# A change to a kernel

A Trainium2 kernel in Tile. Each change is traced through the code before it is run; then its result is given, and at the end why.

## The inputs

From the reference program:

~~~python
kernel_name = 'mk_xattn_ffn_d2_seqx_r8_87b434'
~~~

The reference program's inputs, by name, type and shape:

~~~text
x: float32 [32, 64, 512]
ctx_4096: float32 [32, 64, 512]
L0_xattn_Wq: float32 [512, 4096]
L0_xattn_bq: float32 [4096]
L0_xattn_Wkv: float32 [512, 2048]
L0_xattn_bkv: float32 [2048]
L0_xattn_Wo: float32 [4096, 512]
L0_xattn_bo: float32 [512]
L0_ffn_gate_w: float32 [512, 8]
L0_ffn_up_w: float32 [512, 1024]
L0_ffn_down_w: float32 [1024, 512]
L0_ffn_fc1_w: float32 [512, 256]
L0_ffn_fc2_w: float32 [256, 512]
L0_ffn_expert_w: float32 [256, 256]
L0_ffn_ln_gamma: float32 [512]
L0_ffn_ln_beta: float32 [512]
L1_xattn_wq: float32 [512, 512]
L1_xattn_wk: float32 [128, 512]
L1_xattn_wv: float32 [128, 512]
L1_xattn_wo: float32 [512, 512]
L1_xattn_ln_w: float32 [512]
L1_ffn_W_gate: float32 [512, 8]
L1_ffn_b_gate: float32 [8]
L1_ffn_W_e: float32 [8, 512, 512]
L1_ffn_b_e: float32 [8, 512]
~~~

## The kernel

This version passes the check below.

~~~python
import math
from contextlib import ExitStack
import concourse.bass as bass
import concourse.tile as tile
from concourse import mybir
from concourse.masks import make_identity
from concourse._compat import with_exitstack
F32 = mybir.dt.float32
AF = mybir.ActivationFunctionType
ALU = mybir.AluOpType
AX = mybir.AxisListType
PSUM = bass.MemoryType.PSUM
P = 128
T = 2048
HID = 512
KT = HID // P
CH = 512
NC = T // CH
TT = CH // P
NG = 8
NE = 8
EPS = 1e-5
@with_exitstack
def layers(ctx: ExitStack, tc: tile.TileContext, a: dict, out: bass.AP):
    nc = tc.nc
    const = ctx.enter_context(tc.tile_pool(name="const", bufs=1))
    xpool = ctx.enter_context(tc.tile_pool(name="xres", bufs=1))
    fpool = ctx.enter_context(tc.tile_pool(name="featT", bufs=NC))
    wpool = ctx.enter_context(tc.tile_pool(name="weights", bufs=2))
    work = ctx.enter_context(tc.tile_pool(name="work", bufs=2))
    small = ctx.enter_context(tc.tile_pool(name="small", bufs=4))
    psum = ctx.enter_context(tc.tile_pool(name="psum", bufs=2, space=PSUM))
    def t8(name):
        return work.tile([P, 4, 512], F32, tag="t8", name=name, bufs=4)
    def t4(name):
        return work.tile([P, 2, 512], F32, tag="t4", name=name, bufs=4)
    def t2(name):
        return work.tile([P, 512], F32, tag="t2", name=name, bufs=5)
    def ps_mm(name):
        return psum.tile([P, 512], F32, tag="mm", name=name, bufs=4)
    def ps_sc(name):
        return psum.tile([P, 512], F32, tag="sc", name=name, bufs=2)
    def ps_tr(name):
        return psum.tile([P, 512], F32, tag="tr", name=name, bufs=2)
    def accumulate(ps, pairs):
        for i, (lhsT, rhs) in enumerate(pairs):
            nc.tensor.matmul(ps, lhsT, rhs, start=(i == 0), stop=(i == len(pairs) - 1))
    def slot(name):
        return wpool.tile([P, 5120], F32, tag="w", name=name)
    def rows(ap):
        return ap.rearrange("(k p) n -> p k n", p=P)
    def part(w, at, k, n):
        return w[:, at : at + k * n].rearrange("p (k n) -> p k n", k=k)
    def load_attn0(g):
        w = slot(f"w_a{g}")
        wq, wk = part(w, 0, KT, 512), part(w, 2048, KT, P)
        wv, wo = part(w, 2560, KT, P), part(w, 3072, 4, HID)
        nc.sync.dma_start(wk, rows(a["Wkv"][:, g * P : (g + 1) * P]))
        nc.sync.dma_start(wq, rows(a["Wq"][:, g * 512 : (g + 1) * 512]))
        nc.sync.dma_start(wv, rows(a["Wkv"][:, (NG + g) * P : (NG + g + 1) * P]))
        nc.sync.dma_start(wo, rows(a["Wo"][g * 512 : (g + 1) * 512, :]))
        return wq, wk, wv, wo
    def load_up():
        w = slot("w_up")
        up, fc1 = part(w, 0, KT, 1024), part(w, 4096, KT, 256)
        nc.sync.dma_start(up, rows(a["up_w"]))
        nc.sync.dma_start(fc1, rows(a["fc1_w"]))
        return up, fc1
    def load_down():
        w = slot("w_down")
        down, fc2 = part(w, 0, 8, HID), part(w, 4096, 2, HID)
        nc.sync.dma_start(down, rows(a["down_w"]))
        nc.sync.dma_start(fc2, rows(a["fc2_w"]))
        return down, fc2
    def load_attn1():
        w = slot("w_b")
        wq, wk = part(w, 0, KT, HID), part(w, 2048, KT, P)
        wv, wo = part(w, 2560, KT, P), part(w, 3072, 4, HID)
        nc.sync.dma_start(wk, rows(a["wk1"]))
        nc.sync.dma_start(wq, rows(a["wq1"]))
        nc.sync.dma_start(wv, rows(a["wv1"]))
        nc.sync.dma_start(wo, rows(a["wo1"]))
        return wq, wk, wv, wo
    def load_experts(e):
        w = slot(f"w_e{e}")
        res = []
        for i in range(2):
            we = part(w, i * 2048, KT, HID)
            be = w[:, 4096 + i * 512 : 4096 + (i + 1) * 512]
            nc.sync.dma_start(we, rows(a["W_e"][e + i]))
            nc.sync.dma_start(be, a["b_e"][e + i : e + i + 1, :].broadcast_to([P, HID]))
            res.append((we, be))
        return res
    xs, ctxT = [], []
    for c in range(NC):
        for t in range(TT):
            i = c * TT + t
            x = xpool.tile([P, HID], F32, tag=f"x{i}", name=f"x{i}")
            nc.sync.dma_start(x, a["x"][i * P : (i + 1) * P, :])
            xs.append(x)
        if c == 0:
            w_next = load_attn0(0)
        ct = xpool.tile([P, KT, CH], F32, tag=f"ctx{c}", name=f"ctx{c}")
        nc.sync.dma_start(ct, rows(a["ctxT"][:, c * CH : (c + 1) * CH]))
        ctxT.append(ct)
    def constant(name, shape, src):
        t = const.tile(shape, F32, tag=name, name=name)
        nc.gpsimd.dma_start(t, src)
        return t
    ident = const.tile([P, P], F32, tag="ident", name="ident")
    make_identity(nc, ident)
    bq = constant("bq", [P, 32], a["bqT"])
    bkv = constant("bkv", [P, 16], a["bkvT"])
    bo = constant("bo", [P, HID], a["bo"].broadcast_to([P, HID]))
    gate0 = constant("gate0", [P, KT, NE], rows(a["gate_w"]))
    expert_w = constant("expert_w", [P, 2, 256], rows(a["expert_w"]))
    gamma = constant("gamma", [P, HID], a["gamma"].broadcast_to([P, HID]))
    beta = constant("beta", [P, HID], a["beta"].broadcast_to([P, HID]))
    ln_w = constant("ln_w", [P, KT], a["ln_wT"])
    gate1 = constant("gate1", [P, KT, NE], rows(a["W_gate"]))
    b_gate = constant("b_gate", [P, NE], a["b_gate"].broadcast_to([P, NE]))
    head_mask = const.tile([P, NG], F32, tag="head_mask", name="head_mask")
    nc.gpsimd.memset(head_mask, 1.0)
    nc.gpsimd.affine_select(
        out=head_mask, in_=head_mask, compare_op=ALU.is_ge, fill=0.0,
        base=0, pattern=[[-16, NG]], channel_multiplier=1,
    )
    nc.gpsimd.affine_select(
        out=head_mask, in_=head_mask, compare_op=ALU.is_ge, fill=0.0,
        base=15, pattern=[[16, NG]], channel_multiplier=-1,
    )
    half_mask = const.tile([P, 2], F32, tag="half_mask", name="half_mask")
    nc.gpsimd.memset(half_mask, 0.0)
    nc.gpsimd.memset(half_mask[0:64, 0:1], 1.0)
    nc.gpsimd.memset(half_mask[64:128, 1:2], 1.0)
    earlier = const.tile([P, NE, NE], F32, tag="earlier", name="earlier")
    nc.gpsimd.memset(earlier, 1.0)
    nc.gpsimd.affine_select(
        out=earlier, in_=earlier, compare_op=ALU.is_gt, fill=0.0,
        base=0, pattern=[[1, NE], [-1, NE]], channel_multiplier=0,
    )
    def inv_sqrt(v, name):
        s = small.tile([P, TT], F32, tag="sqrt", name=f"sq_{name}")
        nc.scalar.activation(s, v, AF.Sqrt)
        y = small.tile([P, TT], F32, tag="rsqrt", name=f"rs_{name}")
        nc.vector.reciprocal(y, s)
        u = small.tile([P, TT], F32, tag="newton", name=f"nw_{name}")
        nc.vector.tensor_tensor(u, v, y, ALU.mult)
        nc.vector.tensor_tensor(u, u, y, ALU.mult)
        nc.vector.tensor_scalar(u, u, -0.5, 1.5, ALU.mult, ALU.add)
        nc.vector.tensor_tensor(y, y, u, ALU.mult)
        return y
    def row_stats(tiles, name):
        mv = small.tile([P, TT, 2], F32, tag="mv", name=f"mv_{name}")
        for t, x in enumerate(tiles):
            st = small.tile([P, 6], F32, tag="bnst", name=f"st_{name}_{t}")
            nc.vector.bn_stats(st, x)
            nc.vector.bn_aggr(mv[:, t, :], st)
        v = small.tile([P, TT], F32, tag="var", name=f"v_{name}")
        nc.vector.tensor_scalar(v, mv[:, :, 1], EPS, None, ALU.add)
        return mv, inv_sqrt(v, name)
    def normalized_T(c, name, rms_w=None):
        tiles = xs[c * TT : (c + 1) * TT]
        mv, rstd = row_stats(tiles, name)
        if rms_w is not None:
            ms = small.tile([P, TT], F32, tag="ms", name=f"ms_{name}")
            nc.vector.tensor_tensor(ms, mv[:, :, 1], rstd, ALU.mult)
            nc.vector.tensor_tensor(ms, ms, rstd, ALU.mult)
            nc.vector.tensor_scalar(ms, ms, EPS, None, ALU.add)
            r = inv_sqrt(ms, f"{name}r")
            nc.vector.tensor_tensor(rstd, rstd, r, ALU.mult)
        res = fpool.tile([P, KT, CH], F32, tag="featT", name=f"fT_{name}")
        for t, x in enumerate(tiles):
            h = t2(f"h_{name}_{t}")
            nc.vector.tensor_scalar(
                h, x, mv[:, t, 0:1], rstd[:, t : t + 1], ALU.subtract, ALU.mult
            )
            pt = ps_tr(f"pt_{name}_{t}").rearrange("p (k n) -> p k n", k=KT)
            for k in range(KT):
                nc.tensor.transpose(pt[:, k, :], h[:, k * P : (k + 1) * P], ident)
            dst = res[:, :, t * P : (t + 1) * P]
            if rms_w is None:
                nc.scalar.copy(dst, pt)
            else:
                nc.vector.tensor_tensor(
                    dst, pt, rms_w[:, :, None].broadcast_to([P, KT, P]), ALU.mult
                )
        return res
    def softmax(dst, ps, scale, name):
        d3 = dst.rearrange("p (g m) -> p g m", g=8)
        p3 = ps.rearrange("p (g m) -> p g m", g=8)
        mx = small.tile([P, 8], F32, tag="mx", name=f"mx_{name}")
        nc.vector.tensor_reduce(mx, p3, AX.X, ALU.max)
        nc.vector.tensor_tensor(d3, p3, mx[:, :, None].broadcast_to([P, 8, 64]), ALU.subtract)
        nc.scalar.activation(dst, dst, AF.Exp, scale=scale)
        sm = small.tile([P, 8], F32, tag="sm", name=f"sm_{name}")
        nc.vector.tensor_reduce(sm, d3, AX.X, ALU.add)
        rs = small.tile([P, 8], F32, tag="rs", name=f"rs_{name}")
        nc.vector.reciprocal(rs, sm)
        nc.vector.tensor_tensor(d3, d3, rs[:, :, None].broadcast_to([P, 8, 64]), ALU.mult)
    def q_heads(qT, h):
        v = qT.rearrange("p a (b n) -> p (a b) n", n=P)
        return v[:, (h // 2) * 8 : (h // 2) * 8 + 8, (h % 2) * 64 : (h % 2) * 64 + 64]
    def q_pair(qT, p, b):
        return qT.rearrange("p a (b n) -> p (a b) n", n=P)[:, p * 8 + b, :]
    def add_to_x(i, ps):
        nc.vector.tensor_tensor(xs[i], ps, xs[i], ALU.add)
    hT = []
    for c in range(NC):
        hT.append(normalized_T(c, f"a{c}"))
        for t in range(TT):
            x = xs[c * TT + t]
            nc.gpsimd.tensor_tensor(x, x, bo, ALU.add)
    def attn0_scores(g, c, w):
        wq, wk, wv, _ = w
        n = f"a{g}_{c}"
        pk = ps_mm(f"pk_{n}")
        accumulate(pk, [(wk[:, k, :], ctxT[c][:, k, :]) for k in range(KT)])
        kT = t2(f"kT_{n}")
        nc.scalar.activation(kT, pk, AF.Identity, bias=bkv[:, g : g + 1])
        qT = t8(f"qT_{n}")
        for h in range(4):
            pq = ps_mm(f"pq_{n}_{h}")
            accumulate(
                pq, [(wq[:, k, h * P : (h + 1) * P], hT[c][:, k, :]) for k in range(KT)]
            )
            nc.scalar.activation(
                q_heads(qT, h), pq.rearrange("p (b q) -> p b q", q=64),
                AF.Identity, bias=bq[:, 4 * g + h : 4 * g + h + 1],
            )
        pv = ps_mm(f"pv_{n}")
        for t in range(TT):
            s = slice(t * P, (t + 1) * P)
            accumulate(pv[:, s], [(ctxT[c][:, k, s], wv[:, k, :]) for k in range(KT)])
        v = t2(f"v_{n}")
        nc.vector.tensor_copy(v, pv)
        at = t4(f"at_{n}")
        for p in range(2):
            sc = ps_sc(f"sc_{n}_{p}")
            for b in range(8):
                s = slice(b * 64, (b + 1) * 64)
                nc.tensor.matmul(
                    sc[:, s], q_pair(qT, p, b), kT[:, s], start=True, stop=True
                )
            softmax(at[:, p, :], sc, 1.0 / math.sqrt(128), f"{n}_{p}")
        return v, at
    def attn0_out(g, c, w, v, at):
        wo = w[3]
        n = f"o{g}_{c}"
        atT = work.tile([P, TT, 2, P], F32, tag="t4", name=f"atT_{n}", bufs=4)
        for p in range(2):
            pt = ps_tr(f"pt_{n}_{p}").rearrange("p (t n) -> p t n", t=TT)
            for t in range(TT):
                nc.tensor.transpose(pt[:, t, :], at[:, p, t * P : (t + 1) * P], ident)
            nc.scalar.copy(atT[:, :, p, :], pt)
        oT = t8(f"oT_{n}")
        o5 = oT.rearrange("p h (t r q) -> p h t r q", t=TT, r=2)
        for u in range(2):
            po = [ps_mm(f"po_{n}_{u}_{r}") for r in range(2)]
            for i in range(2):
                t = 2 * u + i
                for r in range(2):
                    rr = slice(64 * r, 64 * r + 64)
                    nc.tensor.matmul(
                        po[r][:, i * 256 : (i + 1) * 256],
                        v[rr, t * P : (t + 1) * P],
                        atT[rr, t, :, :],
                        start=True,
                        stop=True,
                    )
            for r in range(2):
                p4 = po[r].rearrange("p (t h q) -> p t h q", t=2, h=4)
                for i in range(2):
                    nc.vector.tensor_scalar(
                        o5[:, :, 2 * u + i, r, :], p4[:, i, :, :],
                        bkv[:, NG + g : NG + g + 1], None, ALU.add,
                    )
        for t in range(TT):
            pp = ps_mm(f"pp_{n}_{t}")
            accumulate(
                pp, [(oT[:, h, t * P : (t + 1) * P], wo[:, h, :]) for h in range(4)]
            )
            add_to_x(c * TT + t, pp)
    pending = None
    for g in range(NG):
        w = w_next
        if g + 1 < NG:
            w_next = load_attn0(g + 1)
        for c in range(NC):
            scored = attn0_scores(g, c, w)
            if pending is not None:
                attn0_out(*pending)
            pending = (g, c, w, *scored)
    up, fc1 = load_up()
    attn0_out(*pending)
    down, fc2 = load_down()
    for c in range(NC):
        n = f"f{c}"
        fT = normalized_T(c, n)
        lg = ps_tr(f"lg_{n}")
        for t in range(TT):
            accumulate(
                lg[:, t * NE : (t + 1) * NE],
                [(fT[:, k, t * P : (t + 1) * P], gate0[:, k, :]) for k in range(KT)],
            )
        logits = small.tile([P, TT, NE], F32, tag="lg", name=f"lgs_{n}")
        nc.vector.tensor_copy(
            logits, lg[:, : TT * NE].rearrange("p (t e) -> p t e", t=TT)
        )
        top = small.tile([P, TT, NE], F32, tag="top", name=f"top_{n}")
        for t in range(TT):
            nc.vector.max(top[:, t, :], logits[:, t, :])
        rw = small.tile([P, TT], F32, tag="rw", name=f"rw_{n}")
        nc.vector.tensor_tensor(rw, top[:, :, 0], top[:, :, 1], ALU.add)
        xl = t4(f"xl_{n}")
        for m in range(2):
            pl = ps_mm(f"pl_{n}_{m}")
            accumulate(
                pl, [(fc1[:, k, m * P : (m + 1) * P], fT[:, k, :]) for k in range(KT)]
            )
            nc.scalar.copy(xl[:, m, :], pl)
        hs = [t8(f"hs_{n}_{i}") for i in range(2)]
        for i in range(8):
            ph = ps_mm(f"ph_{n}_{i}")
            accumulate(
                ph, [(up[:, k, i * P : (i + 1) * P], fT[:, k, :]) for k in range(KT)]
            )
            r = t2(f"r_{n}_{i}")
            nc.scalar.activation(r, ph, AF.Relu)
            nc.gpsimd.tensor_tensor(hs[i // 4][:, i % 4, :], r, r, ALU.mult)
        eo = t4(f"eo_{n}")
        for m in range(2):
            pe = ps_mm(f"pe_{n}_{m}")
            accumulate(
                pe, [(expert_w[:, l, m * P : (m + 1) * P], xl[:, l, :]) for l in range(2)]
            )
            nc.scalar.copy(eo[:, m, :], pe)
        s8 = t8(f"s_{n}")
        for t in range(TT):
            s = slice(t * P, (t + 1) * P)
            pr = ps_sc(f"pr_{n}_{t}")
            accumulate(pr, [(eo[:, l, s], fc2[:, l, :]) for l in range(2)])
            rt = t2(f"rt_{n}_{t}")
            nc.scalar.activation(rt, pr, AF.Copy, scale=rw[:, t : t + 1])
            pd = ps_mm(f"pd_{n}_{t}")
            accumulate(pd, [(hs[i // 4][:, i % 4, s], down[:, i, :]) for i in range(8)])
            nc.vector.tensor_tensor(s8[:, t, :], pd, rt, ALU.add)
        mv, rstd = row_stats([s8[:, t, :] for t in range(TT)], f"{n}o")
        for t in range(TT):
            y = s8[:, t, :]
            nc.vector.tensor_scalar(
                y, y, mv[:, t, 0:1], rstd[:, t : t + 1], ALU.subtract, ALU.mult
            )
            nc.gpsimd.tensor_tensor(y, y, gamma, ALU.mult)
            nc.gpsimd.tensor_tensor(y, y, beta, ALU.add)
            x = xs[c * TT + t]
            nc.gpsimd.tensor_tensor(x, x, y, ALU.add)
        if c == NC - 1:
            wq1, wk1, wv1, wo1 = load_attn1()
            experts = {0: load_experts(0)}
    def attn1_project(c):
        n = f"b{c}"
        rT = normalized_T(c, n, ln_w)
        pk = ps_mm(f"pk_{n}")
        accumulate(pk, [(wk1[:, k, :], ctxT[c][:, k, :]) for k in range(KT)])
        kT = t2(f"kT_{n}")
        nc.scalar.copy(kT, pk)
        vb = t8(f"vb_{n}").rearrange("p b (i n) -> p (b i) n", n=P)
        for u in range(2):
            pv = ps_mm(f"pv_{n}_{u}")
            for i in range(4):
                b = 4 * u + i
                for r in range(2):
                    accumulate(
                        pv[64 * r : 64 * r + 64, i * P : (i + 1) * P],
                        [
                            (ctxT[c][:, k, b * 64 : (b + 1) * 64], wv1[:, k, :])
                            for k in range(KT)
                        ],
                    )
            nc.vector.tensor_tensor(
                vb[:, 4 * u : 4 * u + 4, :].rearrange("p b (g h d) -> p (b g) h d", h=2, d=16),
                pv.rearrange("p (b h d) -> p b h d", h=2, d=16),
                half_mask[:, None, :, None].broadcast_to([P, 16, 2, 16]),
                ALU.mult,
            )
        qT = t8(f"qT_{n}")
        for j in range(4):
            pq = ps_mm(f"pq_{n}_{j}")
            accumulate(
                pq, [(wq1[:, k, j * P : (j + 1) * P], rT[:, k, :]) for k in range(KT)]
            )
            nc.scalar.copy(q_heads(qT, j), pq.rearrange("p (b q) -> p b q", q=64))
        oT = t8(f"oT_{n}")
        return kT, vb, qT, oT
    def attn1_scores(c, b, proj):
        kT, _, qT, _ = proj
        n = f"b{c}_{b}"
        s = slice(b * 64, (b + 1) * 64)
        kb = t2(f"kb_{n}")
        nc.gpsimd.tensor_tensor(
            kb.rearrange("p (g m) -> p g m", g=NG),
            kT[:, None, s].broadcast_to([P, NG, 64]),
            head_mask[:, :, None].broadcast_to([P, NG, 64]),
            ALU.mult,
        )
        at = t4(f"at_{n}")
        for p in range(2):
            sc = ps_sc(f"sc_{n}_{p}")
            nc.tensor.matmul(sc, q_pair(qT, p, b), kb, start=True, stop=True)
            softmax(at[:, p, :], sc, 0.25, f"{n}_{p}")
        return at
    def attn1_out(c, b, proj, at):
        _, vb, _, oT = proj
        n = f"v{c}_{b}"
        atT = work.tile([P, 4, 2, P], F32, tag="t4", name=f"atT_{n}", bufs=4)
        for p in range(2):
            pt = ps_tr(f"pt_{n}_{p}").rearrange("p (t n) -> p t n", t=4)
            for i in range(4):
                nc.tensor.transpose(pt[:, i, :], at[:, p, i * P : (i + 1) * P], ident)
            nc.scalar.copy(atT[:, :, p, :], pt)
        po = ps_mm(f"po_{n}")
        for i in range(4):
            nc.tensor.matmul(
                po[32 * i : 32 * i + 32, :256],
                vb[:, b, 32 * i : 32 * i + 32],
                atT[:, i, :, :],
                start=True,
                stop=True,
                tile_position=(0, 32 * i),
            )
        nc.vector.tensor_copy(
            oT[:, :, b * 64 : (b + 1) * 64],
            po[:, :256].rearrange("p (j q) -> p j q", j=4),
        )
        if b % 2 == 1:
            t = b // 2
            pp = ps_mm(f"pp_{n}")
            accumulate(
                pp, [(oT[:, j, t * P : (t + 1) * P], wo1[:, j, :]) for j in range(4)]
            )
            add_to_x(c * TT + t, pp)
    pending = None
    for c in range(NC):
        proj = attn1_project(c)
        for b in range(8):
            at = attn1_scores(c, b, proj)
            if pending is not None:
                attn1_out(*pending)
            pending = (c, b, proj, at)
    attn1_out(*pending)
    gT, keep = [], []
    for c in range(NC):
        n = f"e{c}"
        fT = normalized_T(c, n)
        gT.append(fT)
        lg = ps_tr(f"lg_{n}")
        for t in range(TT):
            accumulate(
                lg[:, t * NE : (t + 1) * NE],
                [(fT[:, k, t * P : (t + 1) * P], gate1[:, k, :]) for k in range(KT)],
            )
        logits = small.tile([P, TT, NE], F32, tag="lg", name=f"lgs_{n}")
        nc.vector.tensor_tensor(
            logits,
            lg[:, : TT * NE].rearrange("p (t e) -> p t e", t=TT),
            b_gate[:, None, :].broadcast_to([P, TT, NE]),
            ALU.add,
        )
        rank = small.tile([P, TT, NE], F32, tag="rank", name=f"rank_{n}")
        half = small.tile([P, TT, NE], F32, tag="keep", name=f"keep_{n}")
        for t in range(TT):
            other = logits[:, t, None, :].broadcast_to([P, NE, NE])
            own = logits[:, t, :, None].broadcast_to([P, NE, NE])
            same = small.tile([P, NE, NE], F32, tag="same", name=f"same_{n}_{t}", bufs=2)
            nc.vector.tensor_tensor(same, other, own, ALU.is_equal)
            nc.vector.tensor_tensor(same, same, earlier, ALU.mult)
            over = small.tile([P, NE, NE], F32, tag="over", name=f"over_{n}_{t}", bufs=2)
            nc.vector.tensor_tensor(over, other, own, ALU.is_gt)
            nc.vector.tensor_tensor(over, over, same, ALU.add)
            nc.vector.tensor_reduce(rank[:, t, :], over, AX.X, ALU.add)
        nc.vector.tensor_scalar(half, rank, 1.5, 0.5, ALU.is_lt, ALU.mult)
        keep.append(half)
    for e in range(NE):
        if e % 2 == 0 and e + 2 < NE:
            experts[e + 2] = load_experts(e + 2)
        we, be = experts[e - e % 2][e % 2]
        for i in range(NC * TT):
            c, t = divmod(i, TT)
            n = f"y{e}_{i}"
            py = ps_mm(f"p{n}")
            accumulate(
                py, [(gT[c][:, k, t * P : (t + 1) * P], we[:, k, :]) for k in range(KT)]
            )
            y = t2(n)
            nc.vector.tensor_tensor(y, py, be, ALU.add)
            nc.scalar.activation(y, y, AF.Relu, scale=keep[c][:, t, e : e + 1])
            nc.gpsimd.tensor_tensor(xs[i], xs[i], y, ALU.add)
            if e == NE - 1:
                nc.sync.dma_start(out[i * P : (i + 1) * P, :], xs[i])
def kernel(
    x, ctx_4096, L0_xattn_Wq, L0_xattn_bq, L0_xattn_Wkv, L0_xattn_bkv, L0_xattn_Wo,
    L0_xattn_bo, L0_ffn_gate_w, L0_ffn_up_w, L0_ffn_down_w, L0_ffn_fc1_w, L0_ffn_fc2_w,
    L0_ffn_expert_w, L0_ffn_ln_gamma, L0_ffn_ln_beta, L1_xattn_wq, L1_xattn_wk, L1_xattn_wv,
    L1_xattn_wo, L1_xattn_ln_w, L1_ffn_W_gate, L1_ffn_b_gate, L1_ffn_W_e, L1_ffn_b_e,
):
    import numpy as np
    import concourse.bacc as bacc
    from concourse.bass_utils import run_bass_kernel_spmd
    laid = {
        "x": x.reshape(T, HID),
        "ctxT": ctx_4096.reshape(T, HID).T,
        "Wq": L0_xattn_Wq,
        "bqT": L0_xattn_bq.reshape(32, P).T,
        "Wkv": L0_xattn_Wkv,
        "bkvT": L0_xattn_bkv.reshape(16, P).T,
        "Wo": L0_xattn_Wo,
        "bo": L0_xattn_bo.reshape(1, HID),
        "gate_w": L0_ffn_gate_w,
        "up_w": L0_ffn_up_w,
        "down_w": L0_ffn_down_w,
        "fc1_w": L0_ffn_fc1_w,
        "fc2_w": L0_ffn_fc2_w,
        "expert_w": L0_ffn_expert_w,
        "gamma": L0_ffn_ln_gamma.reshape(1, HID),
        "beta": L0_ffn_ln_beta.reshape(1, HID),
        "wq1": L1_xattn_wq.reshape(NG, 4, 16, HID).transpose(3, 1, 0, 2).reshape(HID, HID),
        "wk1": L1_xattn_wk.T,
        "wv1": L1_xattn_wv.T,
        "wo1": L1_xattn_wo.reshape(HID, NG, 4, 16).transpose(2, 1, 3, 0).reshape(HID, HID),
        "ln_wT": L1_xattn_ln_w.reshape(KT, P).T,
        "W_gate": L1_ffn_W_gate,
        "b_gate": L1_ffn_b_gate.reshape(1, NE),
        "W_e": L1_ffn_W_e,
        "b_e": L1_ffn_b_e,
    }
    nc = bacc.Bacc("TRN2", target_bir_lowering=False, num_devices=1)
    arrays, aps = {}, {}
    for name, v in laid.items():
        v = np.ascontiguousarray(v)
        arrays[f"in_{name}"] = v
        aps[name] = nc.dram_tensor(
            f"in_{name}", v.shape, mybir.dt.from_np(v.dtype), kind="ExternalInput"
        ).ap()
    out = nc.dram_tensor("out_0", (T, HID), F32, kind="ExternalOutput").ap()
    with tile.TileContext(nc) as tc:
        layers(tc, aps, out)
    r = run_bass_kernel_spmd(nc, [arrays], core_ids=[0])
    return r.results[0]["out_0"].reshape(x.shape)
~~~

## The check

Each version is built for the chip and then run in the instruction-level simulator with its race detector on. The run must end, and the outputs must be finite and agree with the reference within bounds. A version can fail by a data race, a semaphore race, a deadlock, NaN or inf, wrong values, a read of memory that it has not written, or a refusal by the build. The simulator fills memory that was never written with NaN and refuses most reads of bytes that still belong to an earlier tile. Tile gives a tile its slot at its first write; tiles of one tag take their slots in the order in which the code first writes them, while other ready work may be reordered; a deadlock over slots is found when the kernel is built.

## Change 1, to the kernel above

~~~diff
--- before.py
+++ after.py
@@ -6,6 +6,7 @@
 from concourse.masks import make_identity
 from concourse._compat import with_exitstack
 F32 = mybir.dt.float32
+I32 = mybir.dt.int32
 AF = mybir.ActivationFunctionType
 ALU = mybir.AluOpType
 AX = mybir.AxisListType
@@ -25,11 +26,12 @@
     nc = tc.nc
     const = ctx.enter_context(tc.tile_pool(name="const", bufs=1))
     xpool = ctx.enter_context(tc.tile_pool(name="xres", bufs=1))
-    fpool = ctx.enter_context(tc.tile_pool(name="featT", bufs=NC))
     wpool = ctx.enter_context(tc.tile_pool(name="weights", bufs=2))
     work = ctx.enter_context(tc.tile_pool(name="work", bufs=2))
     small = ctx.enter_context(tc.tile_pool(name="small", bufs=4))
     psum = ctx.enter_context(tc.tile_pool(name="psum", bufs=2, space=PSUM))
+    dram = ctx.enter_context(tc.tile_pool(name="dram", bufs=1, space=bass.MemoryType.DRAM))
+    arena = xpool.tile([P, NE, KT, HID], F32, tag="arena", name="arena")
     def t8(name):
         return work.tile([P, 4, 512], F32, tag="t8", name=name, bufs=4)
     def t4(name):
@@ -73,24 +75,20 @@
         nc.sync.dma_start(fc2, rows(a["fc2_w"]))
         return down, fc2
     def load_attn1():
-        w = slot("w_b")
-        wq, wk = part(w, 0, KT, HID), part(w, 2048, KT, P)
-        wv, wo = part(w, 2560, KT, P), part(w, 3072, 4, HID)
+        w, u = slot("w_b"), slot("w_bk")
+        wq, wo = part(w, 0, KT, HID), part(w, 2048, 4, HID)
+        vb = u[:, 0:4096].rearrange("p (b n) -> p b n", n=P)
+        kT = [w[:, 4096:4608], w[:, 4608:5120], u[:, 4096:4608], u[:, 4608:5120]]
+        wkv = t4("w_kv")
+        wk, wv = (wkv[:, i, :].rearrange("p (k n) -> p k n", k=KT) for i in range(2))
         nc.sync.dma_start(wk, rows(a["wk1"]))
+        nc.sync.dma_start(wv, rows(a["wv1"]))
         nc.sync.dma_start(wq, rows(a["wq1"]))
-        nc.sync.dma_start(wv, rows(a["wv1"]))
         nc.sync.dma_start(wo, rows(a["wo1"]))
-        return wq, wk, wv, wo
-    def load_experts(e):
-        w = slot(f"w_e{e}")
-        res = []
-        for i in range(2):
-            we = part(w, i * 2048, KT, HID)
-            be = w[:, 4096 + i * 512 : 4096 + (i + 1) * 512]
-            nc.sync.dma_start(we, rows(a["W_e"][e + i]))
-            nc.sync.dma_start(be, a["b_e"][e + i : e + i + 1, :].broadcast_to([P, HID]))
-            res.append((we, be))
-        return res
+        return wq, wk, wv, wo, kT, vb
+    def load_experts():
+        for e in range(NE):
+            nc.sync.dma_start(arena[:, e], rows(a["W_e"][e]))
     xs, ctxT = [], []
     for c in range(NC):
         for t in range(TT):
@@ -100,7 +98,7 @@
             xs.append(x)
         if c == 0:
             w_next = load_attn0(0)
-        ct = xpool.tile([P, KT, CH], F32, tag=f"ctx{c}", name=f"ctx{c}")
+        ct = arena[:, NC + c]
         nc.sync.dma_start(ct, rows(a["ctxT"][:, c * CH : (c + 1) * CH]))
         ctxT.append(ct)
     def constant(name, shape, src):
@@ -113,9 +111,6 @@
     bkv = constant("bkv", [P, 16], a["bkvT"])
     bo = constant("bo", [P, HID], a["bo"].broadcast_to([P, HID]))
     gate0 = constant("gate0", [P, KT, NE], rows(a["gate_w"]))
-    expert_w = constant("expert_w", [P, 2, 256], rows(a["expert_w"]))
-    gamma = constant("gamma", [P, HID], a["gamma"].broadcast_to([P, HID]))
-    beta = constant("beta", [P, HID], a["beta"].broadcast_to([P, HID]))
     ln_w = constant("ln_w", [P, KT], a["ln_wT"])
     gate1 = constant("gate1", [P, KT, NE], rows(a["W_gate"]))
     b_gate = constant("b_gate", [P, NE], a["b_gate"].broadcast_to([P, NE]))
@@ -139,6 +134,31 @@
         out=earlier, in_=earlier, compare_op=ALU.is_gt, fill=0.0,
         base=0, pattern=[[1, NE], [-1, NE]], channel_multiplier=0,
     )
+    before = const.tile([P, P], F32, tag="before", name="before")
+    nc.gpsimd.memset(before, 1.0)
+    nc.gpsimd.affine_select(
+        out=before, in_=before, compare_op=ALU.is_gt, fill=0.0,
+        base=0, pattern=[[1, P]], channel_multiplier=-1,
+    )
+    ones = const.tile([P, P], F32, tag="ones", name="ones")
+    nc.gpsimd.memset(ones, 1.0)
+    steps = const.tile([P, 32], F32, tag="steps", name="steps")
+    nc.gpsimd.iota(
+        steps, pattern=[[1, 32]], base=0, channel_multiplier=0,
+        allow_small_or_imprecise_dtypes=True,
+    )
+    GT = T // 2
+    NL = GT // P
+    NT = 2 * GT // P + NE - 1
+    xg = [dram.tile([NT * P, HID], F32, name=f"xg{i}") for i in range(2)]
+    yg = [dram.tile([NT * P, HID], F32, name=f"yg{i}") for i in range(2)]
+    zero = t2("zero")
+    nc.gpsimd.memset(zero, 0.0)
+    for i in range(2):
+        nc.sync.dma_start(
+            xg[i].rearrange("(m p) n -> p m n", p=P),
+            zero[:, None, :].broadcast_to([P, NT, HID]),
+        )
     def inv_sqrt(v, name):
         s = small.tile([P, TT], F32, tag="sqrt", name=f"sq_{name}")
         nc.scalar.activation(s, v, AF.Sqrt)
@@ -159,7 +179,7 @@
         v = small.tile([P, TT], F32, tag="var", name=f"v_{name}")
         nc.vector.tensor_scalar(v, mv[:, :, 1], EPS, None, ALU.add)
         return mv, inv_sqrt(v, name)
-    def normalized_T(c, name, rms_w=None):
+    def normalized_T(c, name, rms_w=None, res=None, rows_=None):
         tiles = xs[c * TT : (c + 1) * TT]
         mv, rstd = row_stats(tiles, name)
         if rms_w is not None:
@@ -169,9 +189,10 @@
             nc.vector.tensor_scalar(ms, ms, EPS, None, ALU.add)
             r = inv_sqrt(ms, f"{name}r")
             nc.vector.tensor_tensor(rstd, rstd, r, ALU.mult)
-        res = fpool.tile([P, KT, CH], F32, tag="featT", name=f"fT_{name}")
+        if res is None:
+            res = t8(f"fT_{name}")
         for t, x in enumerate(tiles):
-            h = t2(f"h_{name}_{t}")
+            h = t2(f"h_{name}_{t}") if rows_ is None else rows_[:, t, :]
             nc.vector.tensor_scalar(
                 h, x, mv[:, t, 0:1], rstd[:, t : t + 1], ALU.subtract, ALU.mult
             )
@@ -207,7 +228,7 @@
         nc.vector.tensor_tensor(xs[i], ps, xs[i], ALU.add)
     hT = []
     for c in range(NC):
-        hT.append(normalized_T(c, f"a{c}"))
+        hT.append(normalized_T(c, f"a{c}", res=arena[:, c]))
         for t in range(TT):
             x = xs[c * TT + t]
             nc.gpsimd.tensor_tensor(x, x, bo, ALU.add)
@@ -291,6 +312,11 @@
             if pending is not None:
                 attn0_out(*pending)
             pending = (g, c, w, *scored)
+    expert_w = arena[:, 0, 0, :].rearrange("p (k n) -> p k n", k=2)
+    gamma, beta = arena[:, 0, 1, :], arena[:, 0, 2, :]
+    nc.sync.dma_start(expert_w, rows(a["expert_w"]))
+    nc.sync.dma_start(gamma, a["gamma"].broadcast_to([P, HID]))
+    nc.sync.dma_start(beta, a["beta"].broadcast_to([P, HID]))
     up, fc1 = load_up()
     attn0_out(*pending)
     down, fc2 = load_down()
@@ -356,16 +382,12 @@
             x = xs[c * TT + t]
             nc.gpsimd.tensor_tensor(x, x, y, ALU.add)
         if c == NC - 1:
-            wq1, wk1, wv1, wo1 = load_attn1()
-            experts = {0: load_experts(0)}
-    def attn1_project(c):
-        n = f"b{c}"
-        rT = normalized_T(c, n, ln_w)
+            wq1, wk1, wv1, wo1, kT1, vb1 = load_attn1()
+    def attn1_keys(c):
+        n = f"k{c}"
         pk = ps_mm(f"pk_{n}")
         accumulate(pk, [(wk1[:, k, :], ctxT[c][:, k, :]) for k in range(KT)])
-        kT = t2(f"kT_{n}")
-        nc.scalar.copy(kT, pk)
-        vb = t8(f"vb_{n}").rearrange("p b (i n) -> p (b i) n", n=P)
+        nc.scalar.copy(kT1[c], pk)
         for u in range(2):
             pv = ps_mm(f"pv_{n}_{u}")
             for i in range(4):
@@ -378,12 +400,16 @@
                             for k in range(KT)
                         ],
                     )
+            b = 8 * c + 4 * u
             nc.vector.tensor_tensor(
-                vb[:, 4 * u : 4 * u + 4, :].rearrange("p b (g h d) -> p (b g) h d", h=2, d=16),
+                vb1[:, b : b + 4, :].rearrange("p b (g h d) -> p (b g) h d", h=2, d=16),
                 pv.rearrange("p (b h d) -> p b h d", h=2, d=16),
                 half_mask[:, None, :, None].broadcast_to([P, 16, 2, 16]),
                 ALU.mult,
             )
+    def attn1_queries(c):
+        n = f"b{c}"
+        rT = normalized_T(c, n, ln_w)
         qT = t8(f"qT_{n}")
         for j in range(4):
             pq = ps_mm(f"pq_{n}_{j}")
@@ -391,16 +417,14 @@
                 pq, [(wq1[:, k, j * P : (j + 1) * P], rT[:, k, :]) for k in range(KT)]
             )
             nc.scalar.copy(q_heads(qT, j), pq.rearrange("p (b q) -> p b q", q=64))
-        oT = t8(f"oT_{n}")
-        return kT, vb, qT, oT
-    def attn1_scores(c, b, proj):
-        kT, _, qT, _ = proj
+        return qT
+    def attn1_scores(c, b, qT):
         n = f"b{c}_{b}"
         s = slice(b * 64, (b + 1) * 64)
         kb = t2(f"kb_{n}")
         nc.gpsimd.tensor_tensor(
             kb.rearrange("p (g m) -> p g m", g=NG),
-            kT[:, None, s].broadcast_to([P, NG, 64]),
+            kT1[c][:, None, s].broadcast_to([P, NG, 64]),
             head_mask[:, :, None].broadcast_to([P, NG, 64]),
             ALU.mult,
         )
@@ -410,8 +434,8 @@
             nc.tensor.matmul(sc, q_pair(qT, p, b), kb, start=True, stop=True)
             softmax(at[:, p, :], sc, 0.25, f"{n}_{p}")
         return at
-    def attn1_out(c, b, proj, at):
-        _, vb, _, oT = proj
+    pair = {}
+    def attn1_out(c, b, at):
         n = f"v{c}_{b}"
         atT = work.tile([P, 4, 2, P], F32, tag="t4", name=f"atT_{n}", bufs=4)
         for p in range(2):
@@ -423,81 +447,188 @@
         for i in range(4):
             nc.tensor.matmul(
                 po[32 * i : 32 * i + 32, :256],
-                vb[:, b, 32 * i : 32 * i + 32],
+                vb1[:, 8 * c + b, 32 * i : 32 * i + 32],
                 atT[:, i, :, :],
                 start=True,
                 stop=True,
                 tile_position=(0, 32 * i),
             )
+        if b % 2 == 0:
+            pair["o"] = t2(f"oT_{n}").rearrange("p (j q) -> p j q", j=4)
+        oT = pair["o"]
         nc.vector.tensor_copy(
-            oT[:, :, b * 64 : (b + 1) * 64],
+            oT[:, :, (b % 2) * 64 : (b % 2) * 64 + 64],
             po[:, :256].rearrange("p (j q) -> p j q", j=4),
         )
         if b % 2 == 1:
-            t = b // 2
             pp = ps_mm(f"pp_{n}")
-            accumulate(
-                pp, [(oT[:, j, t * P : (t + 1) * P], wo1[:, j, :]) for j in range(4)]
-            )
-            add_to_x(c * TT + t, pp)
+            accumulate(pp, [(oT[:, j, :], wo1[:, j, :]) for j in range(4)])
+            add_to_x(c * TT + b // 2, pp)
+    def route(i):
+        n = f"e{i}"
+        hs, keep = [], small.tile([P, NL, NE], F32, tag="keep", name=f"keep_{n}", bufs=2)
+        for u in range(2):
+            c = 2 * i + u
+            h = t8(f"h_{n}_{u}")
+            hs.append(h)
+            fT = normalized_T(c, f"{n}{u}", rows_=h)
+            lg = ps_tr(f"lg_{n}_{u}")
+            for t in range(TT):
+                accumulate(
+                    lg[:, t * NE : (t + 1) * NE],
+                    [(fT[:, k, t * P : (t + 1) * P], gate1[:, k, :]) for k in range(KT)],
+                )
+            logits = small.tile([P, TT, NE], F32, tag="lg", name=f"lgs_{n}_{u}")
+            nc.vector.tensor_tensor(
+                logits,
+                lg[:, : TT * NE].rearrange("p (t e) -> p t e", t=TT),
+                b_gate[:, None, :].broadcast_to([P, TT, NE]),
+                ALU.add,
+            )
+            rank = small.tile([P, TT, NE], F32, tag="rank", name=f"rank_{n}_{u}")
+            for t in range(TT):
+                other = logits[:, t, None, :].broadcast_to([P, NE, NE])
+                own = logits[:, t, :, None].broadcast_to([P, NE, NE])
+                same = small.tile([P, NE, NE], F32, tag="same", name=f"same_{n}_{u}{t}", bufs=2)
+                nc.vector.tensor_tensor(same, other, own, ALU.is_equal)
+                nc.vector.tensor_tensor(same, same, earlier, ALU.mult)
+                over = small.tile([P, NE, NE], F32, tag="over", name=f"over_{n}_{u}{t}", bufs=2)
+                nc.vector.tensor_tensor(over, other, own, ALU.is_gt)
+                nc.vector.tensor_tensor(over, over, same, ALU.add)
+                nc.vector.tensor_reduce(rank[:, t, :], over, AX.X, ALU.add)
+            nc.vector.tensor_scalar(keep[:, u * TT : (u + 1) * TT, :], rank, 1.5, None, ALU.is_lt)
+        cnt = ps_tr(f"cnt_{n}")
+        k2 = keep.rearrange("p t e -> p (t e)")
+        nc.tensor.matmul(cnt[:, 0:64], before, k2, start=True, stop=True)
+        nc.tensor.matmul(cnt[:, 64:128], ones, k2, start=True, stop=True)
+        tot = small.tile([P, NL, NE], F32, tag="tot", name=f"tot_{n}", bufs=2)
+        nc.vector.tensor_copy(tot, cnt[:, 64:128].rearrange("p (t e) -> p t e", t=NL))
+        run = small.tile([P, NL + 1, NE], F32, tag="run", name=f"run_{n}", bufs=2)
+        nc.vector.memset(run[:, 0, :], 0.0)
+        for t in range(NL):
+            nc.vector.tensor_tensor(run[:, t + 1, :], run[:, t, :], tot[:, t, :], ALU.add)
+        lst = small.tile([P, 3, NE], F32, tag="lst", name=f"lst_{n}", bufs=2)
+        cmp = small.tile([P, NE, NE], F32, tag="same", name=f"cmp_{n}", bufs=2)
+        nc.vector.tensor_scalar(lst[:, 2, :], run[:, NL, :], 1.0 / P, None, ALU.mult)
+        nc.vector.tensor_tensor(
+            cmp,
+            lst[:, 2, :, None].broadcast_to([P, NE, NL]),
+            steps[:, None, 0:NL].broadcast_to([P, NE, NL]),
+            ALU.is_gt,
+        )
+        nc.vector.tensor_reduce(lst[:, 0, :], cmp, AX.X, ALU.add)
+        nc.vector.tensor_tensor(
+            cmp, lst[:, 0, None, :].broadcast_to([P, NE, NE]), earlier, ALU.mult
+        )
+        nc.vector.tensor_reduce(lst[:, 1, :], cmp, AX.X, ALU.add)
+        nc.vector.tensor_tensor(lst[:, 2, :], lst[:, 0, :], lst[:, 1, :], ALU.add)
+        own = small.tile([1, NT, NE], F32, tag="own", name=f"own_{n}", bufs=2)
+        nc.vector.tensor_tensor(
+            own,
+            lst[0:1, 2, None, :].broadcast_to([1, NT, NE]),
+            steps[0:1, 0:NT, None].broadcast_to([1, NT, NE]),
+            ALU.is_le,
+        )
+        ex = small.tile([1, NT], F32, tag="ex", name=f"ex_{n}", bufs=2)
+        nc.vector.tensor_reduce(ex, own, AX.X, ALU.add)
+        exi = small.tile([1, NT], I32, tag="exi", name=f"exi_{n}", bufs=2)
+        nc.vector.tensor_scalar(exi, ex, float(NE - 1), None, ALU.min)
+        pos = small.tile([P, NL, NE], F32, tag="pos", name=f"pos_{n}", bufs=2)
+        nc.vector.tensor_tensor(
+            pos, cnt[:, 0:64].rearrange("p (t e) -> p t e", t=NL), run[:, 0:NL, :], ALU.add
+        )
+        off = small.tile([P, NE], F32, tag="off", name=f"off_{n}", bufs=2)
+        nc.vector.tensor_scalar(off, lst[:, 1, :], float(P), None, ALU.mult)
+        nc.vector.tensor_tensor(
+            pos, pos, off[:, None, :].broadcast_to([P, NL, NE]), ALU.add
+        )
+        nc.vector.tensor_tensor(pos, pos, keep, ALU.mult)
+        two = small.tile([P, 2, NL], F32, tag="two", name=f"two_{n}", bufs=2)
+        nc.vector.tensor_reduce(two[:, 1, :], pos, AX.X, ALU.max)
+        nc.vector.tensor_reduce(two[:, 0, :], pos, AX.X, ALU.add)
+        nc.vector.tensor_tensor(two[:, 0, :], two[:, 0, :], two[:, 1, :], ALU.subtract)
+        at = small.tile([P, 2, NL], I32, tag="at_", name=f"row_{n}", bufs=2)
+        nc.vector.tensor_copy(at, two)
+        for t in range(NL):
+            for r in range(2):
+                nc.gpsimd.indirect_dma_start(
+                    out=xg[i],
+                    out_offset=bass.IndirectOffsetOnAxis(ap=at[:, r, t : t + 1], axis=0),
+                    in_=hs[t // TT][:, t % TT, :],
+                    in_offset=None,
+                )
+        return at, exi
+    def load_rows(i, j0):
+        m = min(4, NT - j0)
+        xr = t8(f"xr_{i}_{j0}")
+        nc.sync.dma_start(
+            xr[:, 0:m, :], xg[i][j0 * P : (j0 + m) * P, :].rearrange("(m p) n -> p m n", p=P)
+        )
+        return xr
+    def expert_tile(i, j, xr, exi):
+        n = f"{i}_{j}"
+        v = [
+            nc.values_load(
+                exi[0:1, j : j + 1], engines=[e], min_val=0, max_val=NE - 1,
+                skip_runtime_bounds_check_because="a count of lists, cut at NE - 1",
+            )
+            for e in (mybir.EngineType.PE, mybir.EngineType.DVE)
+        ]
+        pt = ps_tr(f"px_{n}").rearrange("p (k n) -> p k n", k=KT)
+        for k in range(KT):
+            nc.tensor.transpose(pt[:, k, :], xr[:, j % 4, k * P : (k + 1) * P], ident)
+        xT = work.tile([P, KT, P], F32, tag="t4", name=f"xT_{n}", bufs=4)
+        nc.scalar.copy(xT, pt)
+        py = ps_mm(f"py_{n}")
+        flat = arena.rearrange("p e k n -> p (e k) n")
+        accumulate(
+            py, [(xT[:, k, :], flat[:, bass.ds(v[0] * KT + k, 1), :]) for k in range(KT)]
+        )
+        y = t2(f"y_{n}")
+        nc.vector.tensor_tensor(y, py, be1[:, bass.ds(v[1], 1), :], ALU.add)
+        nc.scalar.activation(y, y, AF.Relu, scale=0.5)
+        nc.sync.dma_start(yg[i][j * P : (j + 1) * P, :], y)
+    def combine(i, t, at):
+        n = f"{i}_{t}"
+        x = xs[i * NL + t]
+        ys = t4(f"ys_{n}")
+        for r in range(2):
+            nc.gpsimd.indirect_dma_start(
+                out=ys[:, r, :],
+                out_offset=None,
+                in_=yg[i],
+                in_offset=bass.IndirectOffsetOnAxis(ap=at[:, r, t : t + 1], axis=0),
+            )
+        nc.vector.tensor_tensor(ys[:, 0, :], ys[:, 0, :], ys[:, 1, :], ALU.add)
+        nc.vector.tensor_tensor(x, x, ys[:, 0, :], ALU.add)
+        nc.sync.dma_start(out[(i * NL + t) * P : (i * NL + t + 1) * P, :], x)
+    for c in range(NC):
+        attn1_keys(c)
+    load_experts()
     pending = None
+    routed = []
     for c in range(NC):
-        proj = attn1_project(c)
+        qT = attn1_queries(c)
         for b in range(8):
-            at = attn1_scores(c, b, proj)
+            at = attn1_scores(c, b, qT)
             if pending is not None:
                 attn1_out(*pending)
-            pending = (c, b, proj, at)
+            pending = (c, b, at)
+            if c == 2 and b == 0:
+                routed.append(route(0))
     attn1_out(*pending)
-    gT, keep = [], []
-    for c in range(NC):
-        n = f"e{c}"
-        fT = normalized_T(c, n)
-        gT.append(fT)
-        lg = ps_tr(f"lg_{n}")
-        for t in range(TT):
-            accumulate(
-                lg[:, t * NE : (t + 1) * NE],
-                [(fT[:, k, t * P : (t + 1) * P], gate1[:, k, :]) for k in range(KT)],
-            )
-        logits = small.tile([P, TT, NE], F32, tag="lg", name=f"lgs_{n}")
-        nc.vector.tensor_tensor(
-            logits,
-            lg[:, : TT * NE].rearrange("p (t e) -> p t e", t=TT),
-            b_gate[:, None, :].broadcast_to([P, TT, NE]),
-            ALU.add,
-        )
-        rank = small.tile([P, TT, NE], F32, tag="rank", name=f"rank_{n}")
-        half = small.tile([P, TT, NE], F32, tag="keep", name=f"keep_{n}")
-        for t in range(TT):
-            other = logits[:, t, None, :].broadcast_to([P, NE, NE])
-            own = logits[:, t, :, None].broadcast_to([P, NE, NE])
-            same = small.tile([P, NE, NE], F32, tag="same", name=f"same_{n}_{t}", bufs=2)
-            nc.vector.tensor_tensor(same, other, own, ALU.is_equal)
-            nc.vector.tensor_tensor(same, same, earlier, ALU.mult)
-            over = small.tile([P, NE, NE], F32, tag="over", name=f"over_{n}_{t}", bufs=2)
-            nc.vector.tensor_tensor(over, other, own, ALU.is_gt)
-            nc.vector.tensor_tensor(over, over, same, ALU.add)
-            nc.vector.tensor_reduce(rank[:, t, :], over, AX.X, ALU.add)
-        nc.vector.tensor_scalar(half, rank, 1.5, 0.5, ALU.is_lt, ALU.mult)
-        keep.append(half)
+    be1 = slot("be")[:, 0 : NE * HID].rearrange("p (e n) -> p e n", e=NE)
     for e in range(NE):
-        if e % 2 == 0 and e + 2 < NE:
-            experts[e + 2] = load_experts(e + 2)
-        we, be = experts[e - e % 2][e % 2]
-        for i in range(NC * TT):
-            c, t = divmod(i, TT)
-            n = f"y{e}_{i}"
-            py = ps_mm(f"p{n}")
-            accumulate(
-                py, [(gT[c][:, k, t * P : (t + 1) * P], we[:, k, :]) for k in range(KT)]
-            )
-            y = t2(n)
-            nc.vector.tensor_tensor(y, py, be, ALU.add)
-            nc.scalar.activation(y, y, AF.Relu, scale=keep[c][:, t, e : e + 1])
-            nc.gpsimd.tensor_tensor(xs[i], xs[i], y, ALU.add)
-            if e == NE - 1:
-                nc.sync.dma_start(out[i * P : (i + 1) * P, :], xs[i])
+        nc.sync.dma_start(be1[:, e, :], a["b_e"][e : e + 1, :].broadcast_to([P, HID]))
+    routed.append(route(1))
+    for i in range(2):
+        at, exi = routed[i]
+        for j in range(NT):
+            if j % 4 == 0:
+                xr = load_rows(i, j)
+            expert_tile(i, j, xr, exi)
+        for t in range(NL):
+            combine(i, t, at)
 def kernel(
     x, ctx_4096, L0_xattn_Wq, L0_xattn_bq, L0_xattn_Wkv, L0_xattn_bkv, L0_xattn_Wo,
     L0_xattn_bo, L0_ffn_gate_w, L0_ffn_up_w, L0_ffn_down_w, L0_ffn_fc1_w, L0_ffn_fc2_w,
~~~

### Trace

**Step 1. The diff, hunk by hunk.**
- `fpool` goes. A DRAM pool and `arena` [P, 8, 4, 512] F32 (64 KiB per partition) arrive.
- `load_attn1` takes two slots of tag "w" and one "t4" tile. `kT` and `vb` become views of the slots.
- `load_experts` writes all of `arena`. `ctxT[c]` becomes `arena[:, 4+c]` and `hT[c]` becomes `arena[:, c]`.
- `expert_w`, `gamma` and `beta` move into `arena[:, 0]`.
- `before`, `ones`, `steps`, `xg`, `yg` and a zero fill are new.
- `normalized_T` gains `res` and `rows_`. Its default result moves to tag "t8".
- Attention 1 splits into keys and queries. Its output uses a pair tile of tag "t2".
- `route`, `load_rows`, `expert_tile` and `combine` replace the dense expert loop.

**Step 2. Space.** `arena` replaces 32 KiB of context and 32 KiB of features. Three 2 KiB constants go (6 KiB). New constants take 512 + 512 + 128 bytes. The larger new small tiles, two buffers each, are `own` 23·8·4 = 736, `run` 288, `tot` 256 and `pos` 256, about 3 KiB; the rest add a few hundred bytes. `keep` stays at 512 in all. Growth is below what was removed.

**Step 3. Lifetimes in `arena`.** Does the gamma load overwrite a live `hT[0]`? The last reader is `pq` in `attn0_scores(7, 0, w)`, before the DMA in code. The pending `attn0_out` reads `v`, `at`, `wo` and `bkv`, and nothing in `arena`. Expert loads follow `attn1_keys(3)`, the last reader of `ctxT`, and the last `gamma`/`beta` reads. All are accesses to one tile, so Tile adds the waits. Every `arena[:, e]` is written before the indexed reads.

**Step 4. Weight slots.** `w_b` holds wq 0..2048, wo 2048..4096 and two keys to 5120. `w_bk` holds `vb` 0..4096 and two more keys. First writes are the wq DMA, then `vb1` in `attn1_keys(0)`; both wait on the releases of up and down. `vb1` index 8c+b runs 0..31, and 32·128 = 4096. `be` is first written after the final `attn1_out`, when `w_b` and `w_bk` have had their last accesses. No cycle appears.

**Step 5. Slots of "t8".** An FFN chunk writes `fT`, `hs0`, `hs1`, `s8`: four tiles, four slots. The next `fT` needs the old `fT`'s slot, free after the up matmuls. At c = 2, b = 0, `qT` lives on until `scores(2,7)`, and `route(0)` writes h0, fT0, h1, fT1. With `qT` that is five names. The fifth, fT1, can have fT0's slot, since fT0 is last read by the u = 0 gate matmuls, which depend on nothing later. Slots come from a free pool, so `qT` need not go first. h0 and h1 end at the scatters, before `rT` of c = 3 must be written. Closed.

**Step 6. Tags "t4" and "t2".** `wkv` takes one of four "t4" slots until the last matmul of `attn1_keys(3)`, and no attention-1 tile is needed for that. The pair tile spans b even to b odd, with `kb` tiles between: fewer than five. `zero` ends at its two DMAs.

**Step 7. The routing arithmetic.** `before[p, q]` is 1 where q − p > 0, so `before.T @ keep` counts earlier rows p < q. `ones` gives per-tile totals, and `run` is an exclusive prefix over t. `lst[:,0]` counts s in 0..7 with count/128 > s, a ceiling; count is at most 1024, so it is at most 8. `earlier[a, b]` is 1 for b < a, giving an exclusive prefix of list starts. Two choices for 1024 rows give at most floor((2048 + 8·127)/128) = 23 tiles, which is `NT`. `own` counts lists ended by tile j; unused tiles clip to 7.

Could position 0 be mistaken for "not kept"? The sum minus the max then yields 0, the right row. Ties are broken by `earlier`, so exactly two experts are kept, in distinct lists. The counts, list starts and positions are small integers, exact in fp32 and in the conversion to `I32`.

**Step 8. PSUM in `route`.** `cnt` receives two start matmuls on disjoint columns of one bank. The second clears bits, not data, as the Trainium skill's PSUM page states, and neither accumulates again. `lg` completes one group before starting the next. VectorE reads at most one PSUM tensor each time.

**Step 9. DRAM order.** Zero fill, 16 scatters, then `load_rows`: each names `xg[i]`, a pool tile, so the dependencies can be tracked. The DMA page warns that DMAs on the same queue are unordered and need completion waits; Tile's semaphores supply these. Each scatter's indices are unique, since rows of one column r occupy distinct list positions. All 23 blocks of `yg[i]` are stored before `combine` gathers from it. Padding rows of `xg` are zero, so nothing unwritten is read. The two names `xg0`, `xg1` have no explicit tag; the printed lines do not show how a name given in a comprehension becomes a tag.

**Step 10. Timing of `route(0)`.** At c = 2, b = 0 the pending entry is (1, 7). `attn1_out` has then added tile 7 to `xs`, so rows 0..1023 are final. `route(1)` follows the last `attn1_out`. `combine` changes `xs` only afterward.

**Step 11. `expert_tile`.** Each register is loaded for the engine that uses it: PE for the matmul operand, DVE for the bias. The index reaches at most 7·4+3 = 31 of 32. Is `be1[:, bass.ds(v[1], 1), :]`, shape [P, 1, 512], acceptable beside `py` [P, 512]? Element counts agree and the extra dimension has size one; partition starts are 0. A shape check inside the builder is not printed. The matmul already accepts [32, 256] against [P, 2, 128]. Whether 46 register loads per engine are hoisted far enough to strain register allocation is likewise unseen. The layer above bass allocates registers.

**Step 12. Expert values.** `scale=0.5` gives relu(0.5(y + b)), equal to the old kept value of 0.5. Unselected experts formerly contributed relu(0) = 0, so two gathered rows reproduce the sum. For j0 = 20, m is 3 and `xr` indexes 0..2, all written.

**Step 13. Weighing.** No certain fault was found. What remains are builder unknowns: the size-one dimension, registers, default tags. The riskiest new access is the indexed read of `arena` after its context and feature bytes are replaced; `load_experts()` after all `attn1_keys(c)` closes it. The forecast is a pass, with a build refusal as the next most likely result.

Verdict before the run: it passes the check (chance of passing: 71 in 100).

### Result

The version passed the check. It also gave the right result on a Trainium2 chip.

## Why change 1 passed

A near version produced NaN or inf:

~~~text
NonfiniteError: xg0_6205 has 7168 nan elements, 2.734375%
~~~

From that version to this one:

~~~diff
--- before.py
+++ after.py
@@ -148,4 +148,16 @@
         allow_small_or_imprecise_dtypes=True,
     )
+    GT = T // 2
+    NL = GT // P
+    NT = 2 * GT // P + NE - 1
+    xg = [dram.tile([NT * P, HID], F32, name=f"xg{i}") for i in range(2)]
+    yg = [dram.tile([NT * P, HID], F32, name=f"yg{i}") for i in range(2)]
+    zero = t2("zero")
+    nc.gpsimd.memset(zero, 0.0)
+    for i in range(2):
+        nc.sync.dma_start(
+            xg[i].rearrange("(m p) n -> p m n", p=P),
+            zero[:, None, :].broadcast_to([P, NT, HID]),
+        )
     def inv_sqrt(v, name):
         s = small.tile([P, TT], F32, tag="sqrt", name=f"sq_{name}")
@@ -453,9 +465,4 @@
             accumulate(pp, [(oT[:, j, :], wo1[:, j, :]) for j in range(4)])
             add_to_x(c * TT + b // 2, pp)
-    GT = T // 2
-    NL = GT // P
-    NT = 2 * GT // P + NE - 1
-    xg = [dram.tile([NT * P, HID], F32, name=f"xg{i}") for i in range(2)]
-    yg = [dram.tile([NT * P, HID], F32, name=f"yg{i}") for i in range(2)]
     def route(i):
         n = f"e{i}"
~~~

The easiest place to break is the row list in DRAM. `NT` is 23, so `xg[i]` has 23·128 = 2944 rows. The 16 scatters of 128 rows write 2048 different ones, leaving 896 as padding at list ends and in unused tiles. `load_rows` still reads every block whole.

The line that keeps this right is the fill from `zero[:, None, :].broadcast_to([P, NT, HID])`, issued before the scatters on the same pool tile. Padding rows are therefore finite, and no index in `at` gathers their results.

The near version lacks that fill; hunk 1 adds it. Its message counts 7168 NaN elements, which is 14 rows of 512. The percentage gives 262144 elements, or 512 rows: the size of one four-tile `load_rows` read of `xg0`. The message does not name the reader, so that one is likely.

The rule comes from the check: memory never written holds NaN, and NaN on the way is a failure. The near version on a chip is not run. Its padding would hold whatever DRAM held, and whether a bad row could spread through the transpose is not settled.

The trace in hindsight. Step 9 decided it: "Padding rows of `xg` are zero, so nothing unwritten is read." Step 13 instead called the `arena` read the riskiest.

Step 6 is false in "with `kb` tiles between: fewer than five". For the pair begun at b = 6 of a chunk before the last, `attn1_queries` of the next chunk writes four `h` tiles and then one `kb` comes before `attn1_out` for b = 7: five first writes, four not `kb`. The pair holds one slot and these rotate through the other four.

The result settles the doubts resting on unseen builder code: the default tags of `xg` (step 9), the size-one dimension and the 46 register loads per engine (step 11).

To carry over. When dense work becomes lists padded to whole tiles, count the rows the scatters write against the rows the loads read, and find the earlier write that covers the difference.
